# A change to a kernel

A Trainium2 kernel in raw Bass. Each change is traced through the code before it is run; then its result is given, and at the end why.

## The inputs

The reference program's inputs, by name, type and shape:

~~~text
x: float32 [4, 512, 256]
ctx_1024: float32 [4, 1601, 256]
L0_xattn_gamma_media: float32 [256]
L0_xattn_beta_media: float32 [256]
L0_xattn_gamma_lat: float32 [256]
L0_xattn_beta_lat: float32 [256]
L0_xattn_Wq: float32 [256, 1024]
L0_xattn_bq: float32 [1024]
L0_xattn_Wkv: float32 [256, 2048]
L0_xattn_bkv: float32 [2048]
L0_xattn_Wo: float32 [1024, 256]
L0_xattn_bo: float32 [256]
L0_ffn_w_router: float32 [256, 8]
L0_ffn_w1: float32 [8, 256, 1024]
L0_ffn_w2: float32 [8, 1024, 256]
L0_ffn_bias: float32 [1, 1, 256]
L1_xattn_Wq: float32 [256, 256]
L1_xattn_Wk: float32 [256, 256]
L1_xattn_Wv: float32 [256, 256]
L1_ffn_W1: float32 [8, 256, 1024]
L1_ffn_b1: float32 [8, 1024]
L1_ffn_W2: float32 [8, 1024, 256]
L1_ffn_b2: float32 [8, 256]
L1_ffn_Wr: float32 [256, 8]
L1_ffn_br: float32 [8]
~~~

## The kernel

This version passes the check below. Parts that the changes do not touch are left out, as marked.

~~~python
import itertools
from contextlib import ExitStack
import concourse.bass as bass
from concourse import mybir
F32 = mybir.dt.float32
F16 = mybir.dt.float16
BF16 = mybir.dt.bfloat16
ALU = mybir.AluOpType
ACT = mybir.ActivationFunctionType
AX = mybir.AxisListType
P = 128
B, S, D = 4, 512, 256
M = 1601
KC = D // P
# ... lines 15 to 30 left out
    def __init__(self, eng, sem, base=0, ):
        self.eng, self.sem, self.count, self.base = eng, sem, 0, base
# ... lines 33 to 47 left out
def attention0(nc, X, identf, io, xst, s_xst):
# ... lines 49 to 125 left out
    def turned(b, group):
# ... lines 127 to 138 left out
    SIZE = {"xs": ST, "xa": ST, "cs": MT, "ca": MT, "ln": ST, "ls": ST, "la": ST, "cn": MT, "sn": ST}
    CS1, CS2, CN1 = 4, 9, 4
    ORDER = [[("xs", 0), ("xa", 0), ("ln", 0), ("ls", 0), ("la", 0), ("cs", 0, CS1), ("sn", 0), ("cs", CS1, CS2),
              ("cs", CS2, MT), ("ca", 0), ("cn", 0, CN1), ("cn", CN1, MT)]]
    ORDER += [[(k, 0) for k in ("xs", "xa", "cs", "ca", "ln", "ls", "la", "cn", "sn")]] * (B - 1)
# ... lines 144 to 154 left out
    NORM_AT = {(0, 0): [("xs", 0, 4)], (0, 1): [("xa", 0, 4)],
               (1, 0): [("cs", 0, 3)], (1, 1): [("cs", 3, 6)], (1, 2): [("cs", 6, 8)], (1, 3): [("cs", 8, 9)],
               (1, 7): [("cs", 9, 11)], (1, 8): [("cs", 11, 13)],
# ... lines 158 to 173 left out
    with ExitStack() as ctx:
        def sb(name, shape, dt):
            return ctx.enter_context(nc.sbuf_tensor("a_" + name, shape, dt))
        def pb(name, shape, dt=F32):
            return ctx.enter_context(nc.psum_tensor("a_" + name, shape, dt))
        used = []
        def sem(name):
            used.append(ctx.enter_context(nc.semaphore("a_" + name)))
            return used[-1]
# ... lines 183 to 186 left out
        xth, xtl = sb("xth", [P, 2, KC, J0], F16), sb("xtl", [P, 2, KC, J0], F16)
# ... lines 188 to 226 left out
        s_const = sem("const")
# ... lines 228 to 285 left out
        def _(g):
            for t, v in ((mhalf, -0.5), (onef, 1.0), (four, 4.0), (mv, 0.0), (oneb, 1.0), (zcol, 0.0)):
                g.memset(t[:], v).then_inc(s_const, 1)
            g.tensor_scalar(minus[:, :], identf[:, :], -1.0, None, ALU.mult).then_inc(s_const, 1)
            g.wait_ge(s_const, 7)
# ... lines 291 to 308 left out
            def item(what):
                if what[0] == "T":
# ... lines 311 to 315 left out
                    g.tensor_tensor(xtl[:, b % 2, k, c0:c0 + cn], tmp[:, o % 2, 0:cn], xth[:, b % 2, k, c0:c0 + cn],
                                    ALU.subtract).then_inc(s_xl, 1)
# ... lines 318 to 334 left out
            def sum_lo(n):
# ... lines 336 to 338 left out
                g.tensor_tensor(sl[:, :], acc[:, n % 2, :], sh[:, :], ALU.subtract).then_inc(s_sl, 1)
# ... lines 340 to 344 left out
            def low(q, i):
                r = rows0(tiles_of(q)[i])
                g.wait_ge(s_pH, q + 1)
                g.tensor_tensor(pl[0:r, q % RP, i, :], pf[0:r, q % RF, i, :], ph[0:r, q % RP, i, :],
                                ALU.subtract).then_inc(s_pG, 1)
# ... lines 350 to 384 left out
        def _(act):
# ... lines 386 to 389 left out
            act.activation(wqh[:, :, :], wq_f, ACT.Copy, scale=WS).then_inc(s_wh, 1)
            act.wait_ge(s_const, 7)
            act.wait_ge(s_lat, 32)
            def item(what):
# ... lines 394 to 407 left out
                elif what[0] == "V":
# ... lines 409 to 411 left out
                    act.activation(vh[0:r, g % 2, j, :], ps[0:r, 0:2 * DH0], ACT.Copy).then_inc(s_ah, 1)
                elif what[0] == "T":
# ... lines 414 to 419 left out
                    act.activation(xth[:, b % 2, k, c0:c0 + cn], ps[:, 0:cn], ACT.Identity, bias=be[:, k:k + 1],
# ... lines 421 to 435 left out
            def sum_hi(n):
# ... lines 437 to 439 left out
                act.activation(sh[:, :], acc[:, n % 2, :], ACT.Copy).then_inc(s_sh, 1)
            def out_hi(n):
# ... lines 442 to 444 left out
                act.activation(oh[:, :], psO[:, :], ACT.Copy, scale=1.0 / 64).then_inc(s_oH, 1)
            for what in OPEN:
                if what == ("Q", 0):
                    act.wait_ge(s_wk, 16)
                    act.activation(wkvh[:, :, 0:INNER], wkv_f[:, :, 0:INNER], ACT.Copy, scale=WS).then_inc(s_wh, 1)
                    act.wait_ge(s_small, 16 * 5)
                    act.wait_ge(s_b16, 2)
                if what == ("K", 0, 0):
                    act.wait_ge(s_wv, 16)
                    act.activation(wkvh[:, :, INNER:], wkv_f[:, :, INNER:], ACT.Copy, scale=WS).then_inc(s_wh, 1)
                if what == ("T", 0, 4):
                    act.wait_ge(s_wo, 16)
                    act.activation(woh[:, :, :], wo_f, ACT.Copy, scale=WS).then_inc(s_wh, 1)
# ... lines 458 to 492 left out
        def _(pe):
# ... lines 494 to 505 left out
            def item(what):
# ... lines 507 to 509 left out
                if what[0] == "Q":
                    n = what[1]
                    b, h = divmod(n, H0)
                    if h == 0:
                        pe.wait_ge(s_xl, turned(b, 0))
                    if n == 0:
                        pe.wait_ge(s_wl, 1)
                    ws = slice(h * DH0, (h + 1) * DH0)
                    for k in range(KC):
                        ins = triple(ps[:, 0:S], wqh[:, k, ws], wql[:, k, ws], xth[:, b % 2, k, 0:S],
                                     xtl[:, b % 2, k, 0:S], k == 0, k == KC - 1)
                elif what[0] == "K":
# ... lines 522 to 524 left out
                    if h == 0:
                        pe.wait_ge(s_xl, turned(b, c))
                    if n == 0:
                        pe.wait_ge(s_wl, 2)
                    ws = slice(h * DH0, (h + 1) * DH0)
                    for k in range(KC):
                        ins = triple(ps[:, 0:cn], wkvh[:, k, ws], wkvl[:, k, ws], xth[:, b % 2, k, c0:c0 + cn],
                                     xtl[:, b % 2, k, c0:c0 + cn], k == 0, k == KC - 1)
                elif what[0] == "V":
# ... lines 534 to 536 left out
                    if 2 * g % H0 == 0:
                        pe.wait_ge(s_xl, turned(b, j // 4))
# ... lines 539 to 541 left out
                    for k in range(KC):
                        cs = slice(j * P, j * P + r)
                        ws = slice(v0, v0 + 2 * DH0)
                        ins = triple(ps[0:r, 0:2 * DH0], xth[:, b % 2, k, cs], xtl[:, b % 2, k, cs], wkvh[:, k, ws],
# ... lines 546 to 574 left out
                elif what[0] == "T":
# ... lines 576 to 581 left out
                    for w in range(4):
# ... lines 583 to 587 left out
                        ins = pe.transpose(ps[:, w * P:w * P + r], src[:, k * P:(k + 1) * P], identf[0:r, 0:r])
                else:
# ... lines 590 to 592 left out
                    for w in range(2):
                        cs = slice((2 * half + w) * P, (2 * half + w + 1) * P)
                        ins = triple(ps[:, w * D:(w + 1) * D], oh[:, cs], ol[:, cs], woh[:, h, :], wol[:, h, :])
                ins.then_inc(s_it, 1)
            def score(n, u, i):
                q, p, j = uid(n, u), n % 2, UNITS[u][i]
                r = rows0(j)
                js = slice(j * P, j * P + r)
# ... lines 601 to 616 left out
            def value(q, i):
# ... lines 618 to 620 left out
                vs = slice(n % 2 * DH0, (n % 2 + 1) * DH0)
# ... lines 622 to 638 left out
            pe.wait_ge(s_const, 7)
# ... lines 640 to 662 left out
        def _(v):
            def x_tile(b, u):
                return X[:, b * ST + u, :]
            def norm(b, kind, lo, hi):
                if lo == 0:
                    if kind == "xs" and b < 2:
                        v.wait_ge(s_xin[b], 16 if b == 0 else 16 * (B - 1))
                    elif kind == "cs":
# ... lines 671 to 679 left out
                    elif kind in ("xa", "ca", "la", "ls"):
                        v.wait_ge(s_st, NORMED[b, {"xa": "xs", "ca": "cs", "la": "ls", "ls": "ln"}[kind]])
                for u in range(lo, hi):
# ... lines 683 to 687 left out
                    elif kind == "cs":
# ... lines 689 to 693 left out
                    elif kind == "ln":
                        ins = v.tensor_scalar(lat[:, u, :], x_tile(b, u), mv[:, u, 0:1], rstd[:, u:u + 1],
                                              ALU.subtract, ALU.mult)
                    elif kind == "sn":
                        ins = v.tensor_scalar(lat[:, u, :], lat[:, u, :], mv[:, u, 0:1], rstd[:, u:u + 1],
                                              ALU.subtract, ALU.mult)
                    else:
                        ins = v.tensor_scalar(cx[0:r, u, :], cx[0:r, u, :], mv[0:r, ST + u, 0:1],
                                              rstd[0:r, ST + u:ST + u + 1], ALU.subtract, ALU.mult)
# ... lines 703 to 705 left out
            def split(i, lo, f, hi):
                v.wait_ge(s_wh, i + 1)
                v.scalar_tensor_tensor(lo, f, WS, hi, ALU.mult, ALU.subtract).then_inc(s_wl, 1)
            def item(what):
                i = IDX[what]
                ps = banks[BANK[i]]
                if what[0] == "Q":
# ... lines 713 to 715 left out
                    v.scalar_tensor_tensor(ql[:, n % 2, :], ps[:, :], bq[:, h:h + 1], qh[:, n % 2, :], ALU.add,
                                           ALU.subtract).then_inc(s_fr, 1)
                elif what[0] == "K":
# ... lines 719 to 722 left out
                    v.scalar_tensor_tensor(kl[:, n % 2, c0:c0 + cn], ps[:, 0:cn], bkv[:, h:h + 1],
                                           kh[:, n % 2, c0:c0 + cn], ALU.add, ALU.subtract).then_inc(s_fr, 1)
                elif what[0] == "V":
# ... lines 726 to 728 left out
                    v.tensor_tensor(vl[0:r, g % 2, j, :], ps[0:r, 0:2 * DH0], vh[0:r, g % 2, j, :],
                                    ALU.subtract).then_inc(s_fr, 1)
# ... lines 731 to 752 left out
            def low(q, i):
                r = rows0(tiles_of(q)[i])
                v.wait_ge(s_pH, q + 1)
                v.tensor_tensor(pl[0:r, q % RP, i, :], pf[0:r, q % RF, i, :], ph[0:r, q % RP, i, :],
                                ALU.subtract).then_inc(s_pL, 1)
            def out_lo(n):
                v.wait_ge(s_oH, n + 1)
                v.scalar_tensor_tensor(ol[:, :], psO[:, :], 1.0 / 64, oh[:, :], ALU.mult,
                                       ALU.subtract).then_inc(s_oL, 1)
            v.wait_ge(s_const, 7)
            for kind in ("xs", "xa", "ln", "ls", "la"):
                whole(0, kind)
            norm(0, "cs", 0, CS1)
            whole(0, "sn")
            split(0, wql[:, :, :], wq_f, wqh[:, :, :])
            norm(0, "cs", CS1, CS2)
# ... lines 769 to 771 left out
            norm(0, "cs", CS2, MT)
# ... lines 773 to 808 left out
                        v.bn_stats(xst[:, t, :], X[:, t, :]).then_inc(s_xst, 1)
            low(NH * U - 1, 0)
            out_lo(NH - 1)
            for what in CLOSE:
                item(what)
    return used
def experts(nc, X, identf, io, layer, yd, out, pool_sems, small, cleared, load_early=None, early_stats=None):
    E, F = 8, 1024
    FT = F // P
    T = B * S
    CH = 256
    IT = CH // P
    CAP = 2 * T // E
    NC = E * CAP // CH if layer == 0 else 2 * T // CH + E - 1
    PAIRS = (NC - 1) // 2
    HI = NC * IT
    ROW = D + E
    MAXC = T // CH
    TC = T // CH
    NTIE = E * TC
    FAR = 8192.0
    U32, I32 = mybir.dt.uint32, mybir.dt.int32
    names = {0: ("L0_ffn_w_router", "L0_ffn_w1", "L0_ffn_w2"),
# ... lines 832 to 838 stand in the diff
    PH = PIECES // 2
    PS = KC * F // PH
    NLO = 4
    NB2 = 4
    NSMALL = 4 if layer else 2
    with ExitStack() as ctx:
        tag = f"f{layer}_"
        def sb(name, shape, dt=F32):
            return ctx.enter_context(nc.sbuf_tensor(tag + name, shape, dt))
        def sem(name):
            return ctx.enter_context(nc.semaphore(tag + name))
# ... lines 850 to 856 stand in the diff
        olo = room[:, 0:2048].bitcast(F16).rearrange("p (q t c) -> p q t c", q=2, c=P)
        ohi = room[:, 2048:2048 + NT * HI].bitcast(F16).rearrange("p (q t c) -> p q t c", q=2, c=HI)
        hf = room[:, 0:1024].rearrange("p (r t) -> p r t", t=CH)
        yb = room[:, 2048:3072].rearrange("p (b u c) -> p b u c", b=2, c=D)
        hh = room[:, 3072:3584].bitcast(F16).rearrange("p (r t) -> p r t", t=CH)
        hl = room[:, 3584:4096].bitcast(F16).rearrange("p (r t) -> p r t", t=CH)
        xb = sb("xb", [P, 2, IT, ROW])
        gate = sb("gate", [P, 2, IT])
        xh, xl = sb("xh", [P, 2, KC, CH], F16), sb("xl", [P, 2, KC, CH], F16)
        early_st, s_early_st = (None, None) if early_stats is None else early_stats
        LATE = 0 if early_stats is None else NT - ST
        st = sb("st", [P, NT - LATE, 6])
        def stats_of(t):
            return st[:, t - LATE, :] if t >= LATE else early_st[:, t, :]
        mv, rstd = sb("mv", [P, NT, 2]), sb("rstd", [P, NT])
        rstdw, shift = sb("rstdw", [P, NT]), sb("shift", [P, NT])
        ve, mhalf = sb("ve", [P, NT]), sb("mhalf", [P, NT])
        wr, wrh, wrl = sb("wr", [P, KC, E]), sb("wrh", [P, KC, E], F16), sb("wrl", [P, KC, E], F16)
        if layer:
            wt = sb("wt", [E, NT, P])
            b2 = sb("b2", [E, D])
            brb = sb("brb", [P, E])
            b1r, b1 = sb("b1r", [E * FT, P]), sb("b1", [P, E, FT])
# ... lines 880 to 890 left out
        b1e = sb("b1e", [P, 2, FT])
        ones, upper = sb("ones", [P, P], F16), sb("upper", [P, P], F16)
        onef, warm = sb("onef", [P, 1]), sb("warm", [P, 1])
        revi = sb("revi", [P, E])
        lg, sh, ex, sc, sc2, eq, cand, wgt, wst = (
            sb(n, [P, NT, E]) for n in ("lg", "sh", "ex", "sc", "sc2", "eq", "cand", "wgt", "wst"))
        tot, tie = cand, sh
        sel = sb("sel", [P, NT + 1, E], F16)
        oh, at = sb("oh", [P, 2, NT, E]), sb("at", [P, 2, NT, E])
        if layer:
            m1, m2, f1, sm = (small[:, NT * i:NT * i + NT] for i in range(4))
        else:
            m1, m2, f1, sm = (sb(n, [P, NT]) for n in ("m1", "m2", "f1", "sm"))
        rs = sb("rs", [P, NT])
        pos, posi = sb("pos", [P, 2, NT]), sb("posi", [P, 2, NT], I32)
        lo, hi16 = sb("lo", [P, 2, NT]), sb("hi16", [P, 2, NT], F16)
        iloi, ihii, tidi, dmpi = sb("iloi", [P, P], I32), sb("ihii", [P, HI], I32), sb("tidi", [P, NT], I32), sb("dmpi", [P, IT], I32)
        ilo, ihi, tid, dmp = sb("ilo", [P, P], F16), sb("ihi", [P, HI], F16), sb("tid", [P, NT]), sb("dmp", [P, IT])
        void = sb("void", [P, NC, IT])
        gidx, sidx = sb("gidx", [P, HI], U32), sb("sidx", [P, HI], U32)
        table = sb("table", [1, NC], I32)
        xrow = nc.dram_tensor(tag + "xrow", (T + layer * CH, D), F32, kind="Internal").ap()
        wrow = nc.dram_tensor(tag + "wrow", (T + layer * CH, E), F32, kind="Internal").ap()
# ... lines 914 to 920 stand in the diff
        s_const = sem("const")
        s_small = sem("small")
        s_w = [sem("w0"), sem("w1")]
        s_wh = sem("wh")
        s_wl = sem("wl")
        s_st = sem("st")
        s_mv = sem("mv")
# ... lines 928 to 936 stand in the diff
        s_lg = sem("lg")
        s_sh = sem("sh")
        s_ex = sem("ex")
        s_sel = sem("sel")
        s_rk = sem("rk")
        s_wst = sem("wst")
        s_hi = sem("hi")
        s_lo = sem("lo")
        s_id = sem("id")
        s_gidx = sem("gidx")
        s_sidx = sem("sidx")
        s_xst = sem("xst")
        s_wd = sem("wd")
        s_base = sem("base")
        s_done = sem("done")
        if layer:
            s_b1 = sem("b1")
            s_wgt = sem("wgt")
            s_tab = sem("tab")
            s_rest = sem("rest")
            s_wtP = sem("wtP")
            s_wtF = sem("wtF")
            s_wbP = sem("wbP")
# ... lines 960 to 985 left out
        def pe_turn(pe, L, m, p):
# ... lines 987 to 989 left out
            for k in range(KC):
                for u in range(IT):
                    ins = pe.transpose(psX[:, k * CH + u * P:k * CH + (u + 1) * P],
                                       xb[:, p, u, k * P:(k + 1) * P], identf[:, :])
            ins.then_inc(L.xP, 1)
        def pe_hidden(pe, L, n, p, e, f):
            dn, pf = before(HR, f)
            pe.wait_ge(L.hF, done(FT, n + dn, pf))
            ps = psH[HR[f]][:, 0:CH]
            for k in range(KC):
                ks = slice(k * F + f * P, k * F + (f + 1) * P)
                a, b_ = (w16[:, bass.ds(e, 1), part, ks].rearrange("p a f -> p (a f)") for part in (0, 1))
# ... lines 1002 to 1005 left out
        def pe_output(pe, L, n, p, e, f):
            ds = slice(f * D, (f + 1) * D)
            a, b_ = (w16[:, bass.ds(e, 1), part, ds].rearrange("p a d -> p (a d)") for part in (2, 3))
# ... lines 1009 to 1011 left out
            for it in range(IT):
                y, h = psY[p * IT + it][:, 0:D], hh[:, PR[f], it * P:(it + 1) * P]
# ... lines 1014 to 1016 left out
            for it in range(IT):
                y, h = psY[p * IT + it][:, 0:D], hl[:, PR[f], it * P:(it + 1) * P]
# ... lines 1019 to 1041 left out
        def split_high(act, e, q):
            half, cs = q // PH, slice(q % PH * PS, (q % PH + 1) * PS)
            act.wait_ge(s_w[half], e * 16 + 16)
            act.nop(nofuse=True)
            w = w16[:, bass.ds(e, 1), 2 * half, cs].rearrange("p a f -> p (a f)")
            act.activation(w, stage[:, half, cs], ACT.Copy, scale=WS).then_inc(s_wh, 1)
        def split_low(v, e, q):
            half, cs = q // PH, slice(q % PH * PS, (q % PH + 1) * PS)
            v.wait_ge(s_wh, e * PIECES + q + 1)
            w = [w16[:, bass.ds(e, 1), 2 * half + part, cs].rearrange("p a f -> p (a f)") for part in (0, 1)]
            v.scalar_tensor_tensor(w[1], stage[:, half, cs], WS, w[0], ALU.mult, ALU.subtract).then_inc(s_wl, 1)
# ... lines 1053 to 1056 left out
        def act_turn(act, L, m, p):
            act.wait_ge(L.xP, m * 2 + p + 3)
            act.activation(xh[:, p, :, :].rearrange("p k t -> p (k t)"), psX[:, :], ACT.Copy).then_inc(L.xH, 1)
        def act_chunk(act, L, m, p, splits, last=False):
# ... lines 1061 to 1064 left out
            for f in range(FT):
                dn, pf = before(PR, f)
                bs = b1e[:, p, f:f + 1] if layer else 0.0
                ps = psH[HR[f]][:, 0:CH]
# ... lines 1069 to 1077 left out
        def dve_turn(v, L, m, p):
            v.wait_ge(L.xH, m * 2 + p + 1)
            v.tensor_tensor(xl[:, p, :, :].rearrange("p k t -> p (k t)"), psX[:, :],
                            xh[:, p, :, :].rearrange("p k t -> p (k t)"), ALU.subtract).then_inc(L.xL, 1)
        def dve_bias(v, L, m, p, e, wait=True):
# ... lines 1083 to 1091 left out
        def dve_chunk(v, L, m, p, take, splits, prepare, last=False):
            n = m * 2 + p
            for f in range(FT):
                dn, pf = before(PR, f)
                v.wait_ge(L.hF, done(FT, n, f))
                v.wait_ge(L.hU, done(FT, n + dn, pf))
                v.tensor_tensor(hl[:, PR[f], :], hf[:, PR[f], :], hh[:, PR[f], :], ALU.subtract).then_inc(L.hL, 1)
                if f == 4 and not last:
                    dve_turn(v, L, m + p, 1 - p)
                if f == 5 and not last:
                    prepare()
                for e, q in split_at(m, p, f) if splits else ():
                    split_low(v, e, q)
            v.wait_ge(L.hU, done(FT, n, FT - 1))
            take(n)
        LOOPS = ((0, (E - 2) // 2, True), ((E - 2) // 2, PAIRS, False)) if layer else ((0, PAIRS, True),)
        TAIL = range(2 * PAIRS, NC)
        @block.sync
        def _(sp):
            sp.dma_start(wr[:, :, :], io[names[0]].rearrange("(k p) e -> p k e", p=P)).then_inc(s_small, 16)
            if layer:
                sp.dma_start(brb[:, :], io["L1_ffn_br"].rearrange("(a e) -> a e", a=1).to_broadcast([P, E])
                             ).then_inc(s_small, 16)
                sp.dma_start(b2[:, :], io["L1_ffn_b2"]).then_inc(s_small, 16)
                sp.dma_start(b1r[:, :], io["L1_ffn_b1"].rearrange("e (f p) -> (e f) p", p=P)).then_inc(s_small, 16)
# ... lines 1117 to 1122 stand in the diff
                    src = io[names[1]][bass.ds(e, 1)].rearrange("a (k p) f -> p (a k) f", p=P)
                    dst = stage[:, 0, :].rearrange("p (k f) -> p k f", k=KC)
                else:
                    src = io[names[2]][bass.ds(e, 1)].rearrange("a (f p) d -> p (a f) d", p=P)
                    dst = stage[:, 1, :].rearrange("p (f d) -> p f d", f=FT)
                sp.dma_start(dst, src).then_inc(s_w[half], 16)
            for half in range(2):
                load_weights(0, half)
            sp.dma_start(yd[0:T, :].rearrange("(t p) c -> p t c", p=P), X[:, :, :]).then_inc(s_base, 16)
            sp.dma_start(yd[T:T + CH, :].rearrange("(t p) c -> p t c", p=P), X[:, 0:IT, :]).then_inc(s_base, 16)
            rows_out = xrow[0:T, :].rearrange("(t p) c -> p t c", p=P)
            for q in range(NQ):
                sp.wait_ge(s_nt, 4 * q + 4)
                sp.dma_start(rows_out[:, 4 * q:4 * q + 4, :], xn[:, 4 * q:4 * q + 4, :]).then_inc(s_xst, 16)
            if layer:
                sp.dma_start(xrow[T:T + CH, :].rearrange("(t p) c -> p t c", p=P), xn[:, 0:IT, :]).then_inc(s_xst, 16)
            sp.wait_ge(s_wst, 1)
            sp.dma_start(wrow[0:T, :].rearrange("(t p) e -> p t e", p=P), wst[:, :, :]).then_inc(s_wd, 16)
            if layer:
                sp.dma_start(wrow[T:T + CH, :].rearrange("(t p) e -> p t e", p=P), wst[:, 0:IT, :]).then_inc(s_wd, 16)
            for half in range(2):
                load_weights(1, half)
            with sp.Fori(2, E) as e:
# ... lines 1146 to 1173 left out
        def _(g):
            k = [0]
            def const(ins):
                ins.then_inc(s_const, 1)
# ... lines 1178 to 1185 left out
            if layer:
# ... lines 1187 to 1189 left out
                g.wait_ge(s_const, k[0])
# ... lines 1191 to 1196 left out
            g.wait_ge(s_const, k[0])
# ... lines 1198 to 1209 left out
            for q in range(2):
                ts = slice(q * NT // 2, (q + 1) * NT // 2)
                g.wait_ge(s_mv, q + 1)
                g.tensor_scalar(ve[:, ts], mv[:, ts, 1], EPS, None, ALU.add).then_inc(s_pool, 1)
                g.wait_ge(s_pool, q + 1)
                g.tensor_tensor(rstd[:, ts], ve[:, ts], mhalf[:, ts], ALU.pow).then_inc(s_rstd, 1)
            g.wait_ge(s_rstd, 2)
            g.sem_inc(s_const, 1)
# ... lines 1218 to 1227 left out
            def add_base(plus_of):
                g.wait_ge(s_base, 32)
                for q in range(NQ):
# ... lines 1231 to 1236 left out
            g.wait_ge(s_xst, 16 * (NQ + layer))
# ... lines 1238 to 1249 left out
            for n in range(NC):
# ... lines 1251 to 1253 left out
                    gather(n + 2)
                    gather_weights(n + 2)
                if n == 0:
                    g.wait_ge(s_bst, 16 * NQ)
                    g.wait_ge(s_sidx, 1)
                else:
                    g.wait_ge(s_ys[(n - 1) % 2], 16 * IT * ((n - 1) // 2 + 1))
                    g.sem_inc(s_yS, 1)
                g.wait_ge(main.yF, n + 3)
                scatter(n)
            if layer:
                g.wait_ge(s_ys[(NC - 1) % 2], 16 * IT * ((NC - 1) // 2 + 1))
                g.sem_inc(s_done, 1)
        @block.scalar
        def _(act):
            for L in loops:
                act.sem_inc(L.hF, FT)
                act.sem_inc(L.hH, FT)
            def normalize(q):
                act.wait_ge(s_shift, q + 1)
                act.nop(nofuse=True)
                for t in range(q * NT // 2, (q + 1) * NT // 2):
                    act.activation(xn[:, t, :], X[:, t, :], ACT.Identity, bias=shift[:, t:t + 1],
# ... lines 1277 to 1286 stand in the diff
            normalize(0)
            if not layer:
                exponentials()
            normalize(1)
            for q in range(PH):
                split_high(act, 0, q)
            if layer:
                exponentials()
            for q in range(PH, PIECES):
                split_high(act, 0, q)
            if layer:
                for q in range(NQ):
                    act.wait_ge(s_wtP, q + 1)
                    act.activation(wt[:, 4 * q:4 * q + 4, :].rearrange("e t p -> e (t p)"), psH[q % 2][0:E, :],
                                   ACT.Copy).then_inc(s_wtF, 1)
                for i in range(NT // 2):
                    act.wait_ge(s_wbP, i + 1)
                    act.activation(wb[:, 2 * i:2 * i + 2, :].rearrange("p t c -> p (t c)"), psH[i % 3][:, :],
                                   ACT.Copy).then_inc(s_wbF, 1)
                    if i == NB2 - 1:
                        for q in range(PH):
                            split_high(act, 1, q)
            act.wait_ge(s_const, 3)
            act.activation(warm[:, :], onef[:, :], GELU)
            act_turn(act, main, 0, 0)
            if layer:
                for q in range(PH, PIECES):
                    split_high(act, 1, q)
            for first_m, last_m, splits in LOOPS:
                with act.Fori(first_m, last_m) as m:
                    for p in range(2):
                        act_chunk(act, main, m, p, splits)
            for n in TAIL:
                act_chunk(act, main, n // 2, n % 2, False, last=n == NC - 1)
            if layer:
                act.wait_ge(s_tab, 2)
                found = act.value_load(flag[0:1, 0:1], min_val=0, max_val=T * E)
                with act.If(found > 0):
                    act.wait_ge(s_done, 1)
                    act_turn(act, ties, 0, 0)
                    with act.Fori(0, NTIE // 2) as m:
                        for p in range(2):
                            act_chunk(act, ties, m, p, False)
        @block.tensor
        def _(pe):
# ... lines 1332 to 1361 stand in the diff
            NR = NT + layer
            flat = sel[:, 0:NR, :].rearrange("p t e -> p (t e)")
            if not layer:
                pe.matmul(psR[:, 0:NR, :], ones[0:1, :], first[:, :, :], start=True, stop=False)
            pe.matmul(psR[:, 0:NR, :].rearrange("p t e -> p (t e)"), upper[:, :], flat, start=bool(layer), stop=False)
            for t in range(1, NR):
                ins = pe.matmul(psR[:, t:NR, :], ones[:, :],
                                sel[:, t - 1, :].unsqueeze(1).broadcast_to([P, NR - t, E]), start=False,
                                stop=(t == NR - 1))
            ins.then_inc(s_rk, 1)
            def pe_weighted_bias(i):
                if i >= 3:
                    pe.wait_ge(s_wbF, i - 2)
                for u in range(2):
                    ins = pe.matmul(psH[i % 3][:, u * D:(u + 1) * D], wt[:, 2 * i + u, :], b2[:, :], start=True, stop=True)
                ins.then_inc(s_wbP, 1)
            if layer:
                pe.wait_ge(s_wgt, 1)
                for q in range(NQ):
                    if q >= 2:
                        pe.wait_ge(s_wtF, q - 1)
                    for u in range(4):
                        ins = pe.transpose(psH[q % 2][0:E, u * P:(u + 1) * P], wgt[:, 4 * q + u, :], identf[:, :])
                    ins.then_inc(s_wtP, 1)
                pe.wait_ge(s_wtF, NQ)
# ... lines 1387 to 1416 left out
            if layer:
                pe.wait_ge(s_rest, 1)
                pe.wait_ge(main.yF, NC + 2)
                pe.matmul(psY[0][0:1, 0:1], onef[:, :], rest[:, :], start=True, stop=True).then_inc(s_rk, 1)
# ... lines 1421 to 1431 left out
        @block.vector
        def _(v):
            v.sem_inc(s_wl, PIECES)
            for L in loops:
                v.sem_inc(L.xL, 1)
                v.sem_inc(L.hL, FT)
                v.sem_inc(L.yF, 2)
            v.sem_inc(s_yS, 2)
            ch = Chain(v, s_st)
            def op(ins):
                ch.step(ins)
                ch.wait()
            def stats(ts):
                for t in ts:
                    ch.step(v.bn_stats(stats_of(t), X[:, t, :]))
            def means(q):
                ch.wait()
                for t in range(q * NT // 2, (q + 1) * NT // 2):
                    ch.step(v.bn_aggr(mv[:, t, :], stats_of(t)))
                ch.wait()
                v.sem_inc(s_mv, 1)
            def shifts(q):
                ts = slice(q * NT // 2, (q + 1) * NT // 2)
# ... lines 1455 to 1465 stand in the diff
                                       ALU.subtract).then_inc(s_wr, 1)
# ... lines 1467 to 1494 stand in the diff
            for to, of in ((ilo, iloi), (ihi, ihii), (tid, tidi), (dmp, dmpi)):
                ch.step(v.tensor_copy(to[:, :], of[:, :]))
            if layer:
                v.wait_ge(s_b1, 1)
                ch.step(v.tensor_copy(b1[:, :, :].rearrange("p e f -> p (e f)"), psY[1][:, 0:E * FT]))
                ch.step(v.tensor_copy(cf[:, :], ci[:, :]))
            def wide(t):
                return t[:, :].unsqueeze(2).broadcast_to([P, NT, E])
            def along(t):
                return t[:, :].unsqueeze(1).broadcast_to([P, NT, E])
            def first_of(src, mval, onehot):
                op(v.tensor_tensor(eq[:, :, :], src, wide(mval), ALU.is_ge))
                op(v.tensor_tensor(cand[:, :, :], eq[:, :, :], along(revi), ALU.mult))
                op(v.tensor_reduce(f1[:, :], cand[:, :, :], AX.X, ALU.max))
                op(v.tensor_tensor(onehot, along(revi), wide(f1), ALU.is_equal))
            products = psY[0][:, 0:NT * E].rearrange("p (t e) -> p t e", e=E)
            v.wait_ge(s_cs, 1)
            op(v.tensor_tensor(sc2[:, :, :], psC.unsqueeze(1).broadcast_to([P, NT, E]),
                               mv[:, :, 0].unsqueeze(2).broadcast_to([P, NT, E]), ALU.mult))
            v.wait_ge(s_lg, 1)
            op(v.tensor_tensor(eq[:, :, :], products, sc2[:, :, :], ALU.subtract))
            op(v.tensor_tensor(lg[:, :, :], eq[:, :, :], wide(rstdw), ALU.mult))
            if layer:
# ... lines 1518 to 1520 left out
            ch.step(v.tensor_tensor(sh[:, :, :], logits, wide(m1), ALU.subtract))
# ... lines 1522 to 1567 left out
            op(v.tensor_tensor(hi16[:, :, :], pos[:, :, :], lo[:, :, :], ALU.subtract))
            v.wait_ge(s_xst, 16 * (NQ + layer))
# ... lines 1570 to 1594 left out
            def take_rows(m, p):
                def take(n):
                    v.wait_ge(s_gate, n + 1)
                    v.wait_ge(s_yS, n + 1)
                    for it in range(IT):
                        ins = v.tensor_scalar(yb[:, p, it, :], psY[p * IT + it][:, 0:D], gate[:, p, it:it + 1], None, ALU.mult)
# ... lines 1601 to 1617 left out
            if layer:
                op(v.tensor_tensor(sc2[:, :, :], eq[:, :, :], sel[:, 0:NT, :], ALU.subtract))
# ... lines 1620 to 1629 left out
            if layer:
                v.wait_ge(s_rk, 2)
                op(v.tensor_copy(flag[:, :], psY[0][0:1, 0:1]))
                v.sem_inc(s_tab, 1)
                def take_ties(e, c, p):
                    def take(n):
                        v.wait_ge(ties.yF, n + 2)
                        for it in range(IT):
# ... lines 1638 to 1640 left out
                            ins = v.scalar_tensor_tensor(xs, psY[p * IT + it][:, 0:D], w, xs, ALU.mult, ALU.add)
# ... lines 1642 to 1660 left out
def attention1(nc, X, identf, io, xd, early, small, s_ys):
# ... lines 1662 to 1763 left out
    with ExitStack() as ctx:
        def sb(name, shape, dt=F32):
            return ctx.enter_context(nc.sbuf_tensor("c_" + name, shape, dt))
        def pb(name, shape):
            return ctx.enter_context(nc.psum_tensor("c_" + name, shape, F32))
        def sem(name):
            return ctx.enter_context(nc.semaphore("c_" + name))
# ... lines 1771 to 1798 left out
        s_const = sem("const")
# ... lines 1800 to 1822 left out
        def _(sp):
# ... lines 1824 to 1836 left out
            def stack(b):
# ... lines 1838 to 1840 left out
                for h in range(H):
                    g, r0 = h // HG, (h % HG) * DH
                    sp.wait_ge(s_fr, last_keys(b, g) + 1)
                    for piece, (k, q) in enumerate(((khs, qhs), (kls, qhs), (khs, qls))):
                        rs = slice(piece * DH, (piece + 1) * DH)
                        sp.dma_start(kst[rs, b % 2, h, :], k[r0:r0 + DH, g, :]).then_inc(s_stack[h], 16)
                        sp.dma_start(qst[rs, b % 2, h, :], q[r0:r0 + DH, g, :]).then_inc(s_stack[h], 16)
            for b in range(B):
                for c in range(1 if b == 0 else 2, NK):
                    load_context(b, c)
                    if (b, c) == (0, 2):
                        sp.wait_ge(s_const, 2)
# ... lines 1853 to 1867 left out
        def _(g):
# ... lines 1869 to 1873 left out
            for i, (t, val) in enumerate(((mhalf[:, :], -0.5), (ones, 1.0),
                                          (vst[:, :, :, :, 2 * DH:VC], WS), (vf[:, :, :, DH:2 * DH], 0.0),
                                          (vf[:, :, :, 2 * DH:VC], WS))):
                g.memset(t, val).then_inc(s_const, 1)
                g.wait_ge(s_const, i + 1)
            rstds(0)
            g.tensor_copy(ident[:, :], identf[:, :]).then_inc(s_pool, 1)
            def low(q, i):
                r = rows1(tiles_of(q)[i])
                g.wait_ge(s_pH, high(q))
                g.tensor_tensor(pl[0:r, q % RP, i, :], pf[0:r, q % RF, i, :], ph[0:r, q % RP, i, :],
                                ALU.subtract).then_inc(s_pG, 1)
# ... lines 1886 to 1910 left out
        def _(act):
            def item(what):
# ... lines 1913 to 1917 left out
                if what[0] == "W":
                    act.activation(wth[:, what[1], :, :].rearrange("p k n -> p (k n)"), ps[:, :], ACT.Copy,
                                   scale=WS).then_inc(s_ah, 1)
                elif what[0] == "T":
                    _, b, c, k = what
                    cn, ks = KCH[c][1], slice(k, k + KC // parts(c))
                    act.activation(cth[:, (b * NK + c) % 2, ks, 0:cn],
                                   ps[:, 0:KC // parts(c) * cn].rearrange("p (k n) -> p k n", n=cn),
                                   ACT.Copy).then_inc(s_ah, 1)
                elif what[0] == "K":
                    _, b, c, g = what
                    c0, cn = KCH[c]
                    gs = slice(g, g + G // parts(c))
# ... lines 1931 to 1933 left out
                    act.activation(khs[:, gs, c0:c0 + cn],
                                   ps[:, 0:G // parts(c) * cn].rearrange("p (g n) -> p g n", n=cn), ACT.Copy,
                                   scale=1.0 / WS).then_inc(s_ah, 1)
                elif what[0] == "V":
                    _, b, u = what
                    j, k, r = UNITS[u][0], len(UNITS[u]), rows1(UNITS[u][-1])
                    act.activation(vst[0:r, b % 2, j:j + k, :, 0:DH],
                                   ps[0:r, 0:k * D].rearrange("p (t h d) -> p t h d", h=H, d=DH),
                                   ACT.Copy).then_inc(s_ah, 1)
                elif what[0] == "N":
                    act.activation(lth[:, what[2], :], ps[:, :], ACT.Copy).then_inc(s_ah, 1)
                elif what[0] == "Q":
# ... lines 1946 to 1949 left out
                    act.activation(qhs[:, g, :], ps[:, :], ACT.Copy, scale=1.0 / WS).then_inc(s_ah, 1)
# ... lines 1951 to 1981 left out
        def _(pe):
# ... lines 1983 to 1986 left out
            def item(what):
# ... lines 1988 to 1991 left out
                if what[0] == "W":
                    for k in range(KC):
                        for g in range(G):
                            o = (k * G + g) * P
                            ins = pe.transpose(ps[:, o:o + P], wf[:, what[1], g, k * P:(k + 1) * P], identf[:, :])
                elif what[0] == "T":
# ... lines 1998 to 2002 left out
                    for kk in range(k, k + KC // parts(c)):
                        for w, j in enumerate(tiles):
                            r = rows1(j)
                            o = (kk - k) * KCH[c][1] + w * P
                            ins = pe.transpose(ps[:, o:o + r], (cx[:, s % 2, :, :] if s else first)[0:r, w, kk * P:(kk + 1) * P],
                                               identf[0:r, 0:r])
                elif what[0] == "K":
# ... lines 2010 to 2013 left out
                    for gg in range(g, g + G // parts(c)):
                        ws = slice(gg * P, (gg + 1) * P)
# ... lines 2016 to 2019 left out
                elif what[0] == "V":
                    _, b, u = what
                    for i, j in enumerate(UNITS[u]):
# ... lines 2023 to 2025 left out
                        js = slice(w * P, w * P + r)
# ... lines 2027 to 2029 left out
                elif what[0] == "N":
                    _, b, k = what
                    pe.wait_ge(s_st, 3 * ST * b + NORMED["nx"])
                    for w in range(ST):
                        ins = pe.transpose(ps[:, w * P:(w + 1) * P], xn[:, w, k * P:(k + 1) * P], identf[:, :])
                elif what[0] == "Q":
                    _, b, g = what
                    pe.wait_ge(s_fr, max(after_dve(("N", b, KC - 1)), after_dve(("W", 2))))
                    ws = slice(g * P, (g + 1) * P)
# ... lines 2039 to 2061 left out
                else:
                    n = what[1]
                    pe.wait_ge(s_oF, n + 1)
                    for it in range(ST):
                        ins = pe.transpose(ps[:, it * VC:(it + 1) * VC], of[:, it * P:(it + 1) * P], identf[0:VC, 0:VC])
# ... lines 2067 to 2114 left out
            pe.wait_ge(s_const, NCONST)
# ... lines 2116 to 2139 left out
        def _(v):
            def norm(b, kind, lo=0, hi=ST):
# ... lines 2142 to 2149 left out
                for u in range(lo, hi):
# ... lines 2151 to 2154 left out
                    else:
                        ins = v.tensor_scalar(xn[:, u, :], X[:, b * ST + u, :], mv[:, u, 0:1], rstd[:, u:u + 1],
                                              ALU.subtract, ALU.mult)
# ... lines 2158 to 2161 left out
            def item(what):
# ... lines 2163 to 2168 left out
                if what[0] == "W":
                    ins = v.scalar_tensor_tensor(wtl[:, what[1], :, :].rearrange("p k n -> p (k n)"), ps[:, :], WS,
                                                 wth[:, what[1], :, :].rearrange("p k n -> p (k n)"), ALU.mult,
                                                 ALU.subtract)
                elif what[0] == "T":
                    _, b, c, k = what
                    s, cn, ks = (b * NK + c) % 2, KCH[c][1], slice(k, k + KC // parts(c))
                    ins = v.tensor_tensor(ctl[:, s, ks, 0:cn],
                                          ps[:, 0:KC // parts(c) * cn].rearrange("p (k n) -> p k n", n=cn),
                                          cth[:, s, ks, 0:cn], ALU.subtract)
                elif what[0] == "K":
                    _, b, c, g = what
                    c0, cn = KCH[c]
                    gs = slice(g, g + G // parts(c))
                    ins = v.scalar_tensor_tensor(kls[:, gs, c0:c0 + cn],
                                                 ps[:, 0:G // parts(c) * cn].rearrange("p (g n) -> p g n", n=cn), 1.0 / WS,
                                                 khs[:, gs, c0:c0 + cn], ALU.mult, ALU.subtract)
                elif what[0] == "V":
# ... lines 2187 to 2190 left out
                    else:
                        ins = v.tensor_tensor(vst[0:r, b % 2, j:j + k, :, DH:2 * DH],
                                              ps[0:r, 0:k * D].rearrange("p (t h d) -> p t h d", h=H, d=DH),
                                              vst[0:r, b % 2, j:j + k, :, 0:DH], ALU.subtract)
                elif what[0] == "N":
                    k = what[2]
                    ins = v.tensor_tensor(ltl[:, k, :], ps[:, :], lth[:, k, :], ALU.subtract)
                elif what[0] == "Q":
                    g = what[2]
                    ins = v.scalar_tensor_tensor(qls[:, g, :], ps[:, :], 1.0 / WS, qhs[:, g, :], ALU.mult, ALU.subtract)
# ... lines 2201 to 2224 left out
            def low(q, i):
# ... lines 2226 to 2229 left out
                v.tensor_tensor(pl[0:r, q % RP, i, :], pf[0:r, q % RF, i, :], ph[0:r, q % RP, i, :],
                                ALU.subtract).then_inc(s_pL, 1)
# ... lines 2232 to 2261 left out
def build(nc, io, out, phases):
    with ExitStack() as ctx:
        X = ctx.enter_context(nc.sbuf_tensor("X", [P, NT, D], F32))
        identf = ctx.enter_context(nc.sbuf_tensor("identf", [P, P], F32))
        s_id = ctx.enter_context(nc.semaphore("s_id"))
        s_early = ctx.enter_context(nc.semaphore("s_early"))
        pool_sems = [([ctx.enter_context(nc.semaphore(f"f{l}_xb{p}")) for p in range(2)],
                      [ctx.enter_context(nc.semaphore(f"f{l}_ys{p}")) for p in range(2)],
                      ctx.enter_context(nc.semaphore(f"f{l}_bst")),
                      [ctx.enter_context(nc.semaphore(f"f{l}_xw{p}")) for p in range(2)]) for l in range(2)]
        sums = [nc.dram_tensor(f"f{l}_sums", (B * S + 2 * P, D), F32, kind="Internal").ap() for l in range(2)]
        with nc.Block(no_gpsimd_drain=True) as block:
            @block.gpsimd
            def _(g):
                g.memset(identf[:, :], 0.0).then_inc(s_id, 1)
                g.wait_ge(s_id, 1)
                g.affine_select(out=identf[:, :], in_=identf[:, :], compare_op=ALU.not_equal, fill=1.0, base=0,
# ... lines 2279 to 2282 left out
        if "A" in phases:
            cleared = attention0(nc, X, identf, io, *early_stats)
        with ExitStack() as two:
# ... lines 2286 to 2292 left out
            if "B" in phases:
                experts(nc, X, identf, io, 0, sums[0], out, pool_sems[0], small, cleared, load_early, early_stats)
            if "C" in phases:
                attention1(nc, X, identf, io, sums[0], (wf[:, :, :, :], first[:, :, :], s_early), small,
                           pool_sems[0][1])
        if "D" in phases:
            experts(nc, X, identf, io, 1, sums[1], out, pool_sems[1], small, ())
# ... lines 2300 to 2318 left out
~~~

## The check

Each version is built for the chip and then run in the instruction-level simulator with its race detector on. The run must end, and the outputs must be finite and agree with the reference within bounds. A version can fail by a data race, a semaphore race, a deadlock, NaN or inf, wrong values, a read of memory that it has not written, or a refusal by the build. The simulator fills memory that was never written with NaN and refuses most reads of bytes that still belong to an earlier tile.

## Change 1, to the kernel above

~~~diff
--- before.py
+++ after.py
@@ -832,7 +832,6 @@
              1: ("L1_ffn_Wr", "L1_ffn_W1", "L1_ffn_W2")}[layer]
     GELU = ACT.Gelu_apprx_tanh if layer == 0 else ACT.Gelu
     NQ = NT // 4
-    GI = KC * NQ
     PR = ring(FT, 4)
     HR = ring(FT, 3)
     PIECES = FT
@@ -850,7 +849,8 @@
         w16 = sb("w16", [P, E, 4, KC * F], F16)
         stage = sb("stage", [P, 2, KC * F])
         late = w16[:, E - 1, :, :].rearrange("p a f -> p (a f)").bitcast(F32)
-        xth, xtl = w16[:, E - 1, 0:2, :], w16[:, E - 1, 2:4, :]
+        xth, xtl = (w16[:, E - 1, a:a + 2, :].rearrange("p a (t c) -> p (a t) c", c=P) for a in (0, 2))
+        xrh, xrl = (w16[:, E - 2, a:a + 2, :].rearrange("p a f -> p (a f)") for a in (0, 2))
         wb = late.rearrange("p (t c) -> p t c", c=D)
         xn = sb("xn", [P, NT, D])
         room = xn[:, :, :].rearrange("p t c -> p (t c)")
@@ -914,7 +914,6 @@
         psH = [ctx.enter_context(nc.psum_tensor(tag + f"psH{i}", [P, 512], F32)) for i in range(3)]
         psX = ctx.enter_context(nc.psum_tensor(tag + "psX", [P, 512], F32))
         psY = [ctx.enter_context(nc.psum_tensor(tag + f"psY{i}", [P, 512], F32)) for i in range(2 * IT)]
-        ring4 = psH + [psX]
         psR = psY[2][:, 0:(NT + 1) * E].rearrange("p (t e) -> p t e", e=E)
         psI = psY[0][:, 0:HI]
         psC = psY[3][:, 0:E]
@@ -928,9 +927,9 @@
         s_pool = sem("pool")
         s_rstd = sem("rstd")
         s_nt = sem("nt")
-        s_tP = sem("tP")
-        s_tH = sem("tH")
-        s_tL = sem("tL")
+        s_rowH = sem("rowH")
+        s_rowL = sem("rowL")
+        s_turned = sem("turned")
         s_wr = sem("wr")
         s_cs = sem("cs")
         s_shift = sem("shift")
@@ -1117,6 +1116,12 @@
             else:
                 sp.dma_start(bias[:, :], io["L0_ffn_bias"].rearrange("a b d -> (a b) d").to_broadcast([P, D])
                              ).then_inc(s_small, 16)
+            for q in range(NQ):
+                cs, ts = slice(4 * q * D, (4 * q + 4) * D), slice(4 * q * KC, (4 * q + 4) * KC)
+                sp.wait_ge(s_rowH, q + 1)
+                sp.dma_start_transpose(xth[:, ts, :], xrh[:, cs]).then_inc(s_turned, 16)
+                sp.wait_ge(s_rowL, q + 1)
+                sp.dma_start_transpose(xtl[:, ts, :], xrl[:, cs]).then_inc(s_turned, 16)
             def load_weights(e, half):
                 sp.wait_ge(s_wl, (e + 1) * PIECES - PIECES + (half + 1) * PH)
                 if half == 0:
@@ -1277,10 +1282,9 @@
                                    scale=rstd[:, t:t + 1]).then_inc(s_nt, 1)
             act.wait_ge(s_small, 16 * NSMALL)
             act.activation(wrh[:, :, :], wr[:, :, :], ACT.Copy, scale=WS).then_inc(s_wr, 1)
-            for i in range(GI):
-                kk, q = i % KC, i // KC
-                act.wait_ge(s_tP, i + 1)
-                act.activation(xth[:, kk, q * 512:q * 512 + 512], ring4[i % 4][:, :], ACT.Copy).then_inc(s_tH, 1)
+            for q in range(NQ):
+                act.activation(xrh[:, 4 * q * D:(4 * q + 4) * D], X[:, 4 * q:4 * q + 4, :].rearrange("p t c -> p (t c)"),
+                               ACT.Copy).then_inc(s_rowH, 1)
             def exponentials():
                 act.wait_ge(s_sh, 1)
                 act.activation(ex[:, :, :], sh[:, :, :], ACT.Exp).then_inc(s_ex, 1)
@@ -1332,30 +1336,21 @@
             for L in loops:
                 pe.sem_inc(L.xP, 2)
                 pe.sem_inc(L.hU, FT)
-            for i in range(GI):
-                kk, q = i % KC, i // KC
-                if i >= 4:
-                    pe.wait_ge(s_tL, i - 3)
-                for u in range(4):
-                    ins = pe.transpose(ring4[i % 4][:, u * P:(u + 1) * P], X[:, 4 * q + u, kk * P:(kk + 1) * P],
-                                       identf[:, :])
-                ins.then_inc(s_tP, 1)
             if layer:
                 pe.wait_ge(s_small, 16 * NSMALL)
                 pe.transpose(psY[1][:, 0:E * FT], b1r[:, :], identf[0:E * FT, 0:E * FT]).then_inc(s_b1, 1)
             pe.wait_ge(s_wr, 2)
-            pe.wait_ge(s_const, 1)
+            pe.wait_ge(s_const, 2)
             for kk in range(KC):
                 for j, w in enumerate((wrh, wrl)):
                     ins = pe.matmul(psC, ones[:, :], w[:, kk, :], start=(kk == 0 and j == 0), stop=(kk == KC - 1 and j == 1))
             ins.then_inc(s_cs, 1)
             for t in range(NT):
-                ts = slice(t * P, (t + 1) * P)
-                if t % 4 == 0:
-                    pe.wait_ge(s_tL, KC * (t // 4) + KC)
+                if t == 0:
+                    pe.wait_ge(s_turned, 2 * NQ * 16)
                 for kk in range(KC):
                     for j, (a, w) in enumerate(((xth, wrh), (xth, wrl), (xtl, wrh))):
-                        ins = pe.matmul(psY[0][:, t * E:(t + 1) * E], a[:, kk, ts], w[:, kk, :],
+                        ins = pe.matmul(psY[0][:, t * E:(t + 1) * E], a[:, t * KC + kk, :], w[:, kk, :],
                                         start=(kk == 0 and j == 0), stop=(kk == KC - 1 and j == 2))
             ins.then_inc(s_lg, 1)
             pe.wait_ge(s_sel, 1)
@@ -1455,11 +1450,11 @@
                 v.wait_ge(s_rstd, q + 1)
                 op(v.scalar_tensor_tensor(shift[:, ts], mv[:, ts, 0], -1.0, rstd[:, ts], ALU.mult, ALU.mult))
                 v.sem_inc(s_shift, 1)
-            def turned_low(i):
-                kk, q = i % KC, i // KC
-                cs = slice(q * 512, q * 512 + 512)
-                v.wait_ge(s_tH, i + 1)
-                v.tensor_tensor(xtl[:, kk, cs], ring4[i % 4][:, :], xth[:, kk, cs], ALU.subtract).then_inc(s_tL, 1)
+            def row_low(q):
+                cs = slice(4 * q * D, (4 * q + 4) * D)
+                v.wait_ge(s_rowH, q + 1)
+                v.tensor_tensor(xrl[:, cs], X[:, 4 * q:4 * q + 4, :].rearrange("p t c -> p (t c)"), xrh[:, cs],
+                                ALU.subtract).then_inc(s_rowL, 1)
             def split_router():
                 v.wait_ge(s_wr, 1)
                 v.scalar_tensor_tensor(wrl[:, :, :], wr[:, :, :], WS, wrh[:, :, :], ALU.mult,
@@ -1467,28 +1462,26 @@
             if early_stats is None:
                 stats(range(0, NT // 2))
                 means(0)
-                turned_low(0)
-                turned_low(1)
+                row_low(0)
                 split_router()
                 stats(range(NT // 2, 3 * NT // 4))
                 shifts(0)
-                turned_low(2)
-                turned_low(3)
+                row_low(1)
+                row_low(2)
                 stats(range(3 * NT // 4, NT))
+                row_low(3)
                 means(1)
-                for i in range(4, GI):
-                    turned_low(i)
             else:
                 v.wait_ge(s_early_st, LATE)
                 stats(range(LATE, NT))
                 means(0)
-                turned_low(0)
+                row_low(0)
                 means(1)
-                turned_low(1)
+                row_low(1)
                 split_router()
                 shifts(0)
-                for i in range(2, GI):
-                    turned_low(i)
+                row_low(2)
+                row_low(3)
             shifts(1)
             op(v.tensor_scalar(rstdw[:, :], rstd[:, :], 1.0 / WS, None, ALU.mult))
             v.wait_ge(s_const, 1)
~~~

### Trace

1. The hunks, in order.
 - `GI` and `ring4` are deleted.
 - `xth`/`xtl` become [P,32,128] views of `w16[:, E-1]`. New `xrh`/`xrl` are [P,4096] views of `w16[:, E-2]`.
 - `s_tP/s_tH/s_tL` become `s_rowH/s_rowL/s_turned`.
 - Sync: eight `dma_start_transpose` go ahead of the weight loads.
 - Scalar: four row copies replace eight PSUM copies.
 - Tensor: the eight transpose groups are gone, the `s_const` wait is 2 instead of 1, `s_turned` is awaited at t == 0, and the index is `a[:, t * KC + kk, :]`.
 - Vector: `row_low(0..3)` replaces `turned_low(0..7)`.

2. Shapes. T = 4*512 = 2048 rows, so 16 tiles, NQ = 4, KC = 2. `w16[:, 6, 0:2, :]` holds 2*2048 = 4096 fp16, exactly 16 tiles of 256 columns. `xrl` takes parts 2 and 3 of the same expert, so the two do not overlap. `xth` splits 2*2048 into 32 blocks of 128. For q = 0, `cs` = 0:1024 and `ts` = 0:8. For q = 2, `cs` = 2048:3072 and `ts` = 16:24. For q = 3, `cs` = 3072:4096 and `ts` = 24:32. Everything ends in bounds, and no SBUF is added.

3. Does the transposed layout suit the matmul? Source column t*256 + kk*128 + d is block 2t + kk, row d. Transposed blockwise, block 2t + kk holds features on partitions and tokens on columns. The matmul takes `a[:, t * KC + kk, :]` as its stationary operand against `w[:, kk, :]`: t = 0 uses blocks 0 and 1, t = 7 uses 14 and 15, t = 15 uses 30 and 31. The high part is fp16(X) and the low part X minus that, the same values as when the split followed the fp32 transpose. The numbers agree.

4. Is the operand legal? The Trainium skill's DMA page asks for an issue from SP or ACT, a 2-byte dtype, an SBUF destination, a partition dimension that is a multiple of 16, 32-byte alignment and no accumulation. Here SP issues, the dtype is F16, there are 128 partitions, and the offsets inside the row are multiples of 2048 bytes. The source is SBUF, which that page's transposes do not exclude. Whether the builder accepts a 2-D source with a 3-D destination is not shown; the element counts match (1024 against 8*128).

5. Can transposes corrupt each other? The skill warns of two transposing streams in flight. All eight sit on SP, one stream, and no remote write is printed. The one consumer waits `2 * NQ * 16` = 128, which is all eight full increments; no partial count is used, so a mix of completions cannot satisfy it early.

6. Does anything deadlock? SP first issues `wr` and `bias` (2*16 in layer 0) or `wr, brb, b2, b1r` (4*16 in layer 1), then waits for `s_rowH` 1. Scalar waits only for `16 * NSMALL` = 32 or 64, copies `wrh`, and makes the four row copies before `normalize(0)`. Those DMAs precede the SP waits, so they arrive. Vector reaches `row_low(0)` after statistics. In the early branch `row_low(2)` and `(3)` follow `shifts(0)`, which needs `s_rstd` 1 from gpsimd, which needs `s_mv` 1, raised by `means(0)` already. In the other branch `means(1)` follows `row_low(3)`; `shifts(0)` again needs only `means(0)`. `s_rowL` reaches 4 without any weight load. Then `load_weights(0, half)` waits `s_wl` 4 and 8, and Vector put 8 there at its start. No cycle in the printed lines.

7. Who writes `xrh` before its reads? Scalar writes chunk q and increments `s_rowH`; Vector and SP both wait q + 1. Vector writes `xrl` and increments `s_rowL`; SP waits q + 1. `xth` and `xtl` come wholly from the DMAs before PE's 128. No byte is read unwritten.

8. Is expert 6's slot overwritten too early? Experts 0 and 1 are split before the loops, into slots 0 and 1. Expert 6 is written from the loops, after Scalar's `act_turn`, which waits for a PE transpose issued after the router matmuls, themselves behind `s_turned` 128. That covers the DMA reads of `xrh` and `xrl`, and through `s_rowL` Vector's reads of `xrh`. `wb` is 4096 fp32, 16 KiB, exactly slot 7, so it misses slot 6; its first write follows `s_wbP`, after PE read `xth`.

9. Is X changed while the new readers use it? Scalar and Vector read X where PE did. PE's old reads needed no wait at block entry, so X is complete. Later writers, if `add_base` is one (its body is left out), wait `s_base` 32. Those base DMAs are issued after SP has waited `s_rowL` 4, so both row passes are finished.

10. Which waits left with PE's block? Previously `s_tL` up to 4 stood before `psC`. Vector's fourth `turned_low` came after `shifts(0)`, so it implied `s_rstd` 1 and hence gpsimd's constants. Now `psC` is preceded by `s_wr` 2, whose second increment is `split_router`, ahead of `shifts(0)`. So `ones` rests on `pe.wait_ge(s_const, 2)` alone. Is `ones` among the first two constants? The lines that order them are left out. The wait was raised from 1 precisely where the indirect cover vanished, and Scalar's wait of 3 guards `onef`; an order `mhalf`, `ones`, `onef` fits all of these. Nothing printed contradicts it. `upper` and `first` are used after `s_sel`, which follows `shifts(1)` and so `s_rstd` 2.

11. PSUM. `psH` and `psX` lose their early use, so their later first writes have fewer readers before them. PE writes psC in `psY[3]` and the products in `psY[0]`, while Vector reads `psC` after `s_cs` and `psY[1]` after `s_b1`; those are separate banks. Each product group still opens with its own start, and groups are not interleaved.

12. Vector's neighbours: `row_low` writes only `xrl`, which no later Vector instruction reads before the slot is refilled. `Chain` counts are untouched, since `turned_low` did not step it either.

13. Weighing. No certain fault was found. The riskiest access is PE's first read of `ones`, closed by `pe.wait_ge(s_const, 2)` provided the unseen constant order fits; next comes the builder's acceptance of the transposes' shapes. Transposed data is closed by `pe.wait_ge(s_turned, 2 * NQ * 16)`. The forecast is a pass.

Verdict before the run: it passes the check (chance of passing: 77 in 100).

### Result

The version passed the check. It also gave the right result on a Trainium2 chip.

## Why change 1 passed

A near version failed with a data race:

~~~text
RaceCondition: Single-core race (core 0)
READ(f0_ones) without proper synchronization with prior op WRITE(f0_ones) which is Pool instruction #897, but this READ is only synchronized with Pool instructions through #896.
Prior Instruction I-20846 :  PL Memset out=[dt.float16@f0_ones_set:[[128, 128], [1, 128]]] mode=Const constant=15360  update:S[f0_const]++1
Current Instruction I-21675 :  PE Matmult wait:S[f0_const]>=1 out=[dt.float32@f0_psY3_set:[[512, 128], [1, 8]]] in=[dt.float16@f0_wrh_set:[[16, 128], [1, 8]], dt.float16@f0_ones_set:[[128, 128], [1, 128]]] start_tensor_calc=True stop_tensor_calc=False tile_size=(128, 128) tile_position=(0, 0) 
~~~

From that version to this one:

~~~diff
--- before.py
+++ after.py
@@ -833,5 +833,4 @@
     GELU = ACT.Gelu_apprx_tanh if layer == 0 else ACT.Gelu
     NQ = NT // 4
-    GI = KC * NQ
     PR = ring(FT, 4)
     HR = ring(FT, 3)
@@ -916,5 +915,4 @@
         psX = ctx.enter_context(nc.psum_tensor(tag + "psX", [P, 512], F32))
         psY = [ctx.enter_context(nc.psum_tensor(tag + f"psY{i}", [P, 512], F32)) for i in range(2 * IT)]
-        ring4 = psH + [psX]
         psR = psY[2][:, 0:(NT + 1) * E].rearrange("p (t e) -> p t e", e=E)
         psI = psY[0][:, 0:HI]
@@ -932,5 +930,5 @@
         s_rowH = sem("rowH")
         s_rowL = sem("rowL")
-        s_turned = [sem(f"turned{q}") for q in range(NQ)]
+        s_turned = sem("turned")
         s_wr = sem("wr")
         s_cs = sem("cs")
@@ -1122,7 +1120,7 @@
                 cs, ts = slice(4 * q * D, (4 * q + 4) * D), slice(4 * q * KC, (4 * q + 4) * KC)
                 sp.wait_ge(s_rowH, q + 1)
-                sp.dma_start_transpose(xth[:, ts, :], xrh[:, cs]).then_inc(s_turned[q], 16)
+                sp.dma_start_transpose(xth[:, ts, :], xrh[:, cs]).then_inc(s_turned, 16)
                 sp.wait_ge(s_rowL, q + 1)
-                sp.dma_start_transpose(xtl[:, ts, :], xrl[:, cs]).then_inc(s_turned[q], 16)
+                sp.dma_start_transpose(xtl[:, ts, :], xrl[:, cs]).then_inc(s_turned, 16)
             def load_weights(e, half):
                 sp.wait_ge(s_wl, (e + 1) * PIECES - PIECES + (half + 1) * PH)
@@ -1343,5 +1341,5 @@
                 pe.transpose(psY[1][:, 0:E * FT], b1r[:, :], identf[0:E * FT, 0:E * FT]).then_inc(s_b1, 1)
             pe.wait_ge(s_wr, 2)
-            pe.wait_ge(s_const, 1)
+            pe.wait_ge(s_const, 2)
             for kk in range(KC):
                 for j, w in enumerate((wrh, wrl)):
@@ -1349,6 +1347,6 @@
             ins.then_inc(s_cs, 1)
             for t in range(NT):
-                if t % 4 == 0:
-                    pe.wait_ge(s_turned[t // 4], 32)
+                if t == 0:
+                    pe.wait_ge(s_turned, 2 * NQ * 16)
                 for kk in range(KC):
                     for j, (a, w) in enumerate(((xth, wrh), (xth, wrl), (xtl, wrh))):
~~~

The weakest place was PE's read of `ones` in the psC matmul. In the kernel before the change, PE first issued eight transpose groups and waited for `s_tL` up to 4. Vector's fourth `turned_low` came after `shifts(0)`, which waits for `s_rstd` 1. Pool raises that after `g.wait_ge(s_const, k[0])`, so the memset of `ones` was likely covered indirectly (the bodies of the constants are left out).

The change removes those groups. `s_wr` 2 is no substitute, since `split_router()` precedes `shifts(0)`. Only the constant wait is left. The near version still had `pe.wait_ge(s_const, 1)`, and its message names the pair: Pool memset #897 of `f0_ones` (I-20846) against PE Matmult I-21675, ordered only through #896. This version has `pe.wait_ge(s_const, 2)`, which takes in the second increment.

The rule, from the message: of the producer's own instructions, here Pool's memsets, a semaphore wait covers only those up to the awaited count. The near version also differed in `s_turned`, four semaphores at 32 each against one at `2 * NQ * 16` = 128. The message does not concern them. One semaphore is sound because only the full total of eight transposes is awaited; the DMA page warns against partial counts.

The trace in hindsight. Step 10 decided it: it found that `s_tL` had been the indirect cover and that `ones` now rests on `pe.wait_ge(s_const, 2)`. The order of the constants was a guess from left-out lines; the near message bears it out for `ones`, #897 not covered at count 1. Step 8 is false in "Experts 0 and 1 are split before the loops": in layer 0 only expert 0 is split there, as `split_high(act, 1, q)` stands under `if layer:`. Slot 6 stays safe through the `act_turn` wait on `L.xP` 3. The pass settles step 4's doubt about a 2-D source with a 3-D destination. Step 9's view of `add_base` and step 5's single stream rest partly on left-out lines.

To carry over. When a change removes a block of work from an engine, list the waits that went with it and follow each to every producer it covered indirectly. Then check that each remaining direct wait's count reaches the write its reader needs.
